# A change to a kernel

A Trainium2 kernel in Tile for eight cores. Each change is traced through the code before it is run; then its result is given, and at the end why.

## The inputs

From the reference program:

~~~python
kernel_name = 'mk_cond_resid_d1_seqx_r4_ac04f9'
~~~

The reference program's inputs, by name, type and shape, before any split over the cores:

~~~text
x: bfloat16 [32, 64, 1024]
cond_512: bfloat16 [32, 128]
L0_cond_weights: bfloat16 [4, 64, 64, 3]
L0_cond_biases: bfloat16 [4, 64]
L0_cond_mod_w: bfloat16 [4, 64, 128]
L0_cond_mod_b: bfloat16 [4, 64]
~~~

## The kernel

This version passes the check below.

~~~python
import concourse.bass as bass
from concourse import mybir
from concourse.libnrt import (
    PhysicalAddress,
    get_dma_mask_from_physical,
    logical_to_physical_core_id,
)
F32 = mybir.dt.float32
BF16 = mybir.dt.bfloat16
ACT = mybir.ActivationFunctionType
OP = mybir.AluOpType
E = mybir.EngineType
L = 1024
PAD = 3
EPS = 1e-8 * 64 * 9
CK = [1.0, 6.0, 15.0, 20.0, 15.0, 6.0, 1.0]
CHUNKS = [(256, 256, 1, 0), (512, 256, 1, 0), (0, 256, 2, 768)]
PIECES = [(252, 516), (0, 252), (516, 1024)]
GROUPS = [(1, 4), (4, 8)]
def input_shard_spec():
    ax = ("core_a", "core_b", "hbm")
    return {"x": (ax, None, None), "cond_512": (ax, None)}
def kernel(tc, ins, outs):
    nc = tc.nc
    x, style = ins["x"], ins["cond_512"]
    w, bias = ins["L0_cond_weights"], ins["L0_cond_biases"]
    mw, mb = ins["L0_cond_mod_w"], ins["L0_cond_mod_b"]
    out = outs[0]
    pe, dve, act, pool = nc.tensor, nc.vector, nc.scalar, nc.gpsimd
    H = (slice(0, 64), slice(64, 128))
    with tc.sbuf_pool(name="sb", bufs=1) as sb, tc.psum_pool(name="ps", bufs=1) as ps:
        n_bank = [0]
        def bank(shape, tag="bank", bufs=5):
            n_bank[0] += 1
            return ps.tile(shape, F32, name=f"bk{n_bank[0]}", tag=tag, bufs=bufs)
        edge_bank = lambda shape: bank(shape, "edge", 2)
        T = lambda shape, dt, name: sb.tile(shape, dt, name=name)
        zero = T([128, 64], BF16, "zero")
        STY = T([128, 128], BF16, "STY")
        MB = T([128, 64], BF16, "MB")
        BI = T([128, 64], BF16, "BI")
        warm = T([128, 1], F32, "warm")
        eps = T([128, 1], F32, "eps")
        mw_sb = T([128, 2, 128], BF16, "mw_sb")
        w_sb = T([128, 4, 192], BF16, "w_sb")
        X = T([128, 2, L], BF16, "X")
        ident = T([128, 128], BF16, "ident")
        CI = T([64, 7, 64], BF16, "CI")
        Y = T([128, 2, L + 2 * PAD], BF16, "Y")
        Z = T([128, 2, 20], F32, "Z")
        Y2 = T([128, 2, 16], BF16, "Y2")
        Y3 = T([128, 2, 16], F32, "Y3")
        csz = [wd * ns for _, wd, ns, _ in CHUNKS]
        Rcv = [T([128, 7, 2, c], BF16, f"rcv{j}") for j, c in enumerate(csz)]
        O = [T([128, 2, c], BF16, f"O{j}") for j, c in enumerate(csz)]
        styT = T([128, 2, 2, 2], BF16, "styT")
        sty8 = styT[:].rearrange("p h a t -> p (h a t)")
        mwT = T([128, 4, 64], BF16, "mwT")
        WT = T([128, 4, 3, 64], BF16, "WT")
        SQ = T([64, 4, 3, 64], BF16, "SQ")
        s2q = T([64, 4, 8], BF16, "s2q")
        s16 = T([128, 4, 4], F32, "s16")
        sq = T([128, 4, 8], F32, "sq")
        d16 = T([128, 4, 8], F32, "d16")
        mbT = T([128, 4], F32, "mbT")
        W1s = T([128, 2, 3, 64], BF16, "W1s")
        W4s = T([128, 3, 64], F32, "W4s")
        B0 = T([128, 2, 3, 64], BF16, "B0")
        V = T([128, 2, 5, 64], BF16, "V")
        W2c = T([128, 9, 64], BF16, "W2c")
        G = T([128, 2, 7, 64], BF16, "G")
        e23 = T([128, 2], F32, "e23")
        dd = T([128, 2], F32, "dd")
        db = T([128, 2], F32, "db")
        sc2 = T([128, 2, 2], F32, "sc2")
        sv = T([64, 8], BF16, "sv")
        v3 = T([64, 8], F32, "v3")
        v3b = T([64, 8], BF16, "v3b")
        bt = T([128, 2], F32, "bt")
        btt = T([128, 2], F32, "btt")
        XB = T([128, 2, L], F32, "XB")
        XE = T([128, 2, 2, 2], F32, "XE")
        XBe = T([128, 2, 2, 5], BF16, "XBe")
        wv = w[:, :, :, :].rearrange("l o c k -> o l (c k)")
        xv = x[:, :, :].rearrange("(t h) c l -> t (h c) l", h=2)
        wk = lambda rows, l, k: w_sb[rows, l].rearrange("p (c k) -> p k c", k=3)[:, k]
        flat = lambda ap: ap.rearrange("p a b c -> p (a b c)")
        def bc(ap, n):
            return ap.unsqueeze(2).to_broadcast([ap.shape[0], 2, n])
        with tc.collective(
            replica_groups=[list(range(8))], shared_outs=[r[:] for r in Rcv], sems=7 * len(CHUNKS)
        ) as cc, tc.manual_schedule(engines={E.PE, E.DVE, E.Activation, E.Pool, E.SP}):
            S = bank([128, 512], "small", 1)
            psv = S[:, 0:32].rearrange("p (l n) -> p l n", l=4)
            p_mb = S[:, 32:36]
            p_st = S[:, 40:48].rearrange("p (a h t) -> p a h t", a=2, h=2)
            pdv = S[:, 64:96].rearrange("p (l n) -> p l n", l=4)
            p_b = S[:, 96:104]
            p_b2 = S[:, 104:106]
            def mm2(dst, lhsT, rhs, **kw):
                for c in range(2):
                    pe.matmul(dst[H[c]], lhsT, rhs, **kw)
            def fill(n, cols):
                for _ in range(n):
                    mm2(S[:, 256 : 256 + cols], zero[:], zero[:, 0:1].to_broadcast([128, cols]), start=True, stop=True)
            dve.memset(zero[:], 0.0)
            dve.memset(STY[:], 0.0)
            dve.memset(eps[:], EPS)
            dve.memset(MB[:], 0.0)
            dve.memset(BI[:], 0.0)
            nc.sync.dma_start(out=STY[0:4], in_=style[:, :])
            nc.scalar.dma_start(
                out=mw_sb[:], in_=mw[:, :, :].rearrange("l c s -> (l c) s").rearrange("(p a) s -> p a s", a=2)
            )
            act.activation(warm[:], zero[:, 0:1], ACT.Sqrt)
            nc.sync.dma_start(out=w_sb[0:64], in_=wv)
            nc.scalar.dma_start(out=X[:, 0], in_=xv[0])
            nc.sync.dma_start(out=MB[0:4], in_=mb[:, :])
            nc.scalar.dma_start(out=BI[0:4], in_=bias[:, :])
            nc.sync.dma_start(out=X[:, 1], in_=xv[1])
            pool.memset(ident[:], 0.0)
            pool.affine_select(
                out=ident[:], in_=ident[:], compare_op=OP.not_equal, fill=1.0,
                base=0, pattern=[[-1, 128]], channel_multiplier=1,
            )
            nc.gpsimd.dma_start(out=w_sb[64:128, 1:3], in_=wv[:, 1:3])
            for ap in (Z[:], Y2[:], Y3[:], Y[:, :, 0:PAD], Y[:, :, L + PAD :]):
                pool.memset(ap, 0.0)
            for k in range(7):
                dve.tensor_scalar(CI[:, k], ident[0:64, 0:64], CK[k] / 32.0, None, op0=OP.mult)
            fill(8, 256)
            pe.matmul(p_st[:, 0], STY[:], ident[:, 0:4], start=True, stop=True)
            pe.matmul(p_st[:, 1], STY[:], ident[:, 0:4].rearrange("p (t h) -> p h t", t=2), start=True, stop=True)
            dve.tensor_copy(styT[:].rearrange("p h a t -> p a h t"), p_st)
            p_mw = bank([128, 2, 128])
            for a in range(2):
                pe.matmul(p_mw[:, a], mw_sb[:, a], ident[:], start=True, stop=True)
            mwv = mwT[:].rearrange("p l c -> p (l c)").rearrange("p (q a) -> p a q", a=2)
            dve.tensor_copy(mwv[:, :, 64:128], p_mw[:, :, 64:128])
            act.copy(mwv[:, :, 0:64], p_mw[:, :, 0:64])
            p_w23 = bank([128, 2, 3, 64])
            p_w01 = bank([128, 2, 3, 64])
            p_wt = {0: p_w01[:, 0], 1: p_w01[:, 1], 2: p_w23[:, 0], 3: p_w23[:, 1]}
            for l in (2, 3, 0, 1):
                for k in range(3):
                    mm2(p_wt[l][:, k], wk(H[0], l, k), ident[0:64, 0:64], start=True, stop=True)
            act.activation(SQ[:, 2], p_wt[2][0:64], ACT.Square)
            dve.tensor_copy(WT[:, 3], p_wt[3])
            for l in range(4):
                mm2(psv[:, l], MB[:], ident[:, l : l + 1].to_broadcast([128, 8]), start=(l == 0), stop=False, skip_group_check=True)
            for l in (2, 3, 0, 1):
                kw = dict(start=False, stop=True, skip_group_check=True)
                pe.matmul(psv[H[0], l], mwT[:, l], sty8, **kw)
                pe.matmul(psv[H[1], l, 0:4], mwT[:, l], sty8[:, 4:8], **kw)
            act.activation(s2q[:], psv[0:64], ACT.Square)
            dve.tensor_copy(s16[:], psv[:, :, 0:4])
            act.activation(SQ[:, 0:2], p_w01[0:64], ACT.Square)
            pool.tensor_scalar(W4s[:], WT[:, 3], s16[:, 3, 1:2], None, op0=OP.mult)
            pool.tensor_tensor(e23[:], s16[:, 2, 2:4], s16[:, 1, 2:4], op=OP.mult)
            pool.tensor_tensor(SQ[:, 3], WT[0:64, 3], WT[0:64, 3], op=OP.mult)
            for t in range(2):
                act.activation(W1s[:, t], p_wt[0], ACT.Copy, scale=s16[:, 0, 2 + t : 3 + t])
            pA = edge_bank([128, 5, 64])
            pB = edge_bank([128, 4, 64])
            first = {0: True, 1: True}
            def blur_w(t):
                for par in (0, 1):
                    Ks = list(range(par, 7, 2))
                    u0 = Ks[0] - t
                    up = u0 % 2
                    pos = (u0 + 2) // 2 if up == 0 else (u0 + 1) // 2
                    mm2(
                        (pA if up == 0 else pB)[:, pos : pos + len(Ks)], wk(H[0], 1, t), CI[:, par:7:2],
                        start=first[up], stop=(t == 1), skip_group_check=True,
                    )
                    first[up] = False
            def demod(l):
                for k in range(3):
                    kw = dict(start=(k == 0), stop=(k == 2), skip_group_check=True)
                    pe.matmul(pdv[H[0], l], SQ[:, l, k], s2q[:, l], **kw)
                    pe.matmul(pdv[H[1], l, 0:4], SQ[:, l, k], s2q[:, l, 4:8], **kw)
            def rsqrt(rows, l, cols):
                act.activation(sq[rows, l, cols], pdv[rows, l, cols], ACT.Sqrt, bias=eps[rows])
                dve.reciprocal(d16[rows, l, cols], sq[rows, l, cols])
            blur_w(2)
            demod(2)
            rsqrt(slice(0, 128), 2, slice(0, 4))
            dve.tensor_scalar(B0[:, 0], WT[:, 3], s16[:, 3, 0:1], d16[:, 2, 0:1], op0=OP.mult, op1=OP.mult)
            act.activation(B0[:, 1], W4s[:], ACT.Copy, scale=d16[:, 2, 1:2])
            blur_w(0)
            blur_w(1)
            mm2(p_mb, BI[:], ident[:, 0:4], start=True, stop=True)
            demod(0)
            demod(1)
            dve.tensor_copy(mbT[:], p_mb)
            act.copy(W2c[:, 0:5], pA[:])
            dve.tensor_copy(W2c[:, 5:9], pB[:])
            pV = [bank([128, 5, 64]) for _ in range(2)]
            for t3 in range(3):
                for r in range(2):
                    for c in range(2):
                        pe.matmul(
                            pV[r][H[c], t3 : t3 + 3], wk(H[r], 2, t3), B0[H[r], c],
                            start=(t3 == 0), stop=(t3 == 2), skip_group_check=True,
                        )
            demod(3)
            rsqrt(slice(0, 128), slice(0, 2), slice(0, 4))
            dve.tensor_tensor(dd[:], d16[:, 0, 0:2], d16[:, 1, 0:2], op=OP.mult)
            dve.tensor_scalar(db[:], d16[:, 1, 0:2], mbT[:, 0:1], None, op0=OP.mult)
            for s0 in range(2):
                dve.tensor_scalar(V[:, 0, s0:5:2], pV[0][:, s0:5:2], e23[:, 0:1], None, op0=OP.mult)
                act.activation(V[:, 1, s0:5:2], pV[1][:, s0:5:2], ACT.Copy, scale=e23[:, 1:2])
            act.activation(sv[:], psv[0:64, 2], ACT.Copy, scale=mbT[0:64, 1:2])
            act.copy(WT[:, 2], p_wt[2])
            def conv1(j, on_dve):
                c0, c1 = PIECES[j]
                p = [bank([128, 512]) for _ in range(2)]
                for i, q in enumerate((0, -1, 1)):
                    lo, hi = max(c0, -q), min(c1, L - q)
                    for r in range(2):
                        for c in range(2):
                            pe.matmul(
                                p[r][H[c], lo - c0 : hi - c0], W1s[H[r], c, q + 1], X[H[r], c, lo + q : hi + q],
                                start=(i == 0), stop=(i == 2), skip_group_check=True,
                            )
                for r in range(2):
                    dst, src = Y[:, r, PAD + c0 : PAD + c1], p[r][:, 0 : c1 - c0]
                    if r in on_dve:
                        dve.tensor_scalar(dst, src, dd[:, r : r + 1], db[:, r : r + 1], op0=OP.mult, op1=OP.add)
                    else:
                        act.activation(dst, src, ACT.Identity, scale=dd[:, r : r + 1], bias=db[:, r : r + 1])
            conv1(0, (0,))
            pG = [bank([128, 7, 64]) for _ in range(2)]
            us = [-2, 0, 2, 4, 6, -1, 1, 3, 5]
            def g_part(lst):
                for i in lst:
                    u = us[i]
                    s0 = u % 2
                    ns = 3 if s0 == 0 else 2
                    q0 = (s0 + u - 4) // 2 + 3
                    for r in range(2):
                        for c in range(2):
                            pe.matmul(
                                pG[r][H[c], q0 : q0 + ns], W2c[H[r], i], V[H[r], c, s0:5:2],
                                start=(i == 0), stop=(i == 8), skip_group_check=True,
                            )
            g_part(range(9))
            for k in range(3):
                pe.matmul(p_b[0:64], WT[0:64, 2, k], sv[:], start=(k == 0), stop=(k == 2))
            rsqrt(slice(0, 64), 2, slice(4, 8))
            rsqrt(slice(0, 128), 3, slice(0, 4))
            dve.scalar_tensor_tensor(v3[:], p_b[0:64], 2.0, d16[0:64, 2], op0=OP.mult, op1=OP.mult)
            dve.scalar_tensor_tensor(v3b[:], v3[:], mbT[0:64, 2:3], psv[0:64, 3], op0=OP.add, op1=OP.mult)
            for k in range(3):
                for c in range(2):
                    pe.matmul(
                        p_b2[H[c]], WT[0:64, 3, k], v3b[:, 4 * c + 2 : 4 * c + 4], start=(k == 0), stop=(k == 2)
                    )
            for a, b in ((0, 4), (4, 7)):
                dve.tensor_copy(G[:, 0, a:b], pG[0][:, a:b])
                act.copy(G[:, 1, a:b], pG[1][:, a:b])
            dve.tensor_tensor(bt[:], p_b2, d16[:, 3, 2:4], op=OP.mult)
            dve.tensor_scalar(btt[:], bt[:], mbT[:, 3:4], None, op0=OP.add)
            def xb(a, b, t, eng):
                if eng is act:
                    act.activation(XB[:, t, a:b], X[:, t, a:b], ACT.Identity, bias=btt[:, t : t + 1])
                else:
                    eng.tensor_scalar(XB[:, t, a:b], X[:, t, a:b], btt[:, t : t + 1], None, op0=OP.add)
            xb(256, 512, 0, act)
            xb(256, 512, 1, act)
            def main(j):
                c0, wd, ns, stride = CHUNKS[j]
                n = wd * ns
                p = [bank([128, n]) for _ in range(2)]
                order = [3, 0, 1, 2, 4, 5, 6]
                for i, q in enumerate(order):
                    for r in range(2):
                        for c in range(2):
                            src = Y[H[r], c, c0 + q : c0 + q + max(n, (ns - 1) * stride + wd)]
                            if ns > 1:
                                src = bass.AP(src.tensor, src.offset, [list(src.ap[0]), [stride, ns], [1, wd]])
                            pe.matmul(p[r][H[c]], G[H[r], c, q], src, start=(i == 0), stop=(i == 6))
                return p
            def finish(j, p):
                c0, wd, ns, stride = CHUNKS[j]
                for r in range(2):
                    sc = d16[:, 3, 2 + r : 3 + r]
                    for s_ in range(ns):
                        a, b, o_ = c0 + s_ * stride, c0 + s_ * stride + wd, s_ * wd
                        lo, hi = (2 if a == 0 else 0), (wd - 2 if b == L else wd)
                        dve.scalar_tensor_tensor(
                            O[j][:, r, o_ + lo : o_ + hi], p[r][:, o_ + lo : o_ + hi], sc,
                            XB[:, r, a + lo : a + hi], op0=OP.mult, op1=OP.add,
                        )
            def send(j):
                for arm in tc.SwitchCoreId([E.Pool], n=256):
                    rank = arm.logical % 8
                    node = arm.node_id_4
                    phys = [logical_to_physical_core_id(arm.logical - rank + i, node) for i in range(8)]
                    if rank:
                        pa = PhysicalAddress.from_phys(phys[0], node_id=node)
                        cc.remote_dma(
                            Rcv[j][:, rank - 1], O[j][:], remote_sem=cc.sems[7 * j + rank - 1],
                            pid=pa.pnc, routing_id=pa.rid,
                            dma_engine_mask=get_dma_mask_from_physical(phys[rank], phys[0]),
                        )
                    else:
                        cc.wait_entry_barrier(synchronizes=[Rcv[j][:]])
                        for s in range(7):
                            n = get_dma_mask_from_physical(phys[s + 1], phys[0]).bit_count()
                            cc.wait_inc(cc.sems[7 * j + s], n, acquire=[Rcv[j][:, s]])
            ov = out[:, :, :].rearrange("(q h) c l -> (h c) q l", h=2)
            pid = nc.sync.partition_id()
            def store(j, r0, r1):
                c0, wd, ns, stride = CHUNKS[j]
                src = O[j][:] if r0 == 0 else Rcv[j][:, r0 - 1 : r1 - 1].rearrange("p r t c -> p (r t) c")
                for s_ in range(ns):
                    a = c0 + s_ * stride
                    nc.sync.dma_start(
                        out=ov[:, 2 * r0 : 2 * r1, a : a + wd], in_=src[:, :, s_ * wd : (s_ + 1) * wd],
                        cond=(pid == 0),
                    )
            conv1(1, ())
            p0 = main(0)
            conv1(2, ())
            finish(0, p0)
            send(0)
            xe_src = X[:].rearrange("p t (a b) -> p t a b", b=2)[:, :, 0:512:511]
            pool.tensor_scalar(XE[:], xe_src, mbT[:, 3:4], None, op0=OP.add)
            pool.tensor_scalar(sc2[:, 0], s16[:, 2, 0:2], 0.25, None, op0=OP.mult)
            pool.tensor_scalar(sc2[:, 1], s16[:, 3, 0:2], 0.125, None, op0=OP.mult)
            xb(512, 768, 0, act)
            xb(512, 768, 1, act)
            for a, b in ((0, 256), (768, 1024)):
                for t in range(2):
                    xb(a, b, t, act)
            pz = [edge_bank([128, 2, 2, 10]) for r in range(2)]
            for r in range(2):
                for k, o_, n, a in ((0, 0, 5, 1), (2, 0, 5, 0), (1, 1, 4, 1)):
                    e0 = Y[H[r], 0, PAD - 1 + a : PAD - 1 + a + n]
                    e4 = bass.AP(e0.tensor, e0.offset, [list(e0.ap[0]), [L + 2 * PAD, 2], [L - 4, 2], [1, n]])
                    pe.matmul(
                        pz[r][H[r], :, :, o_ : o_ + 2 * n - 1 : 2], wk(H[r], 1, k), e4,
                        start=(k == 0), stop=(k == 1), skip_group_check=True,
                    )
            p1 = main(1)
            for r in range(2):
                for sd in range(2):
                    dve.tensor_tensor(
                        Z[H[r], :, 1 + 9 * sd : 10 + 9 * sd], pz[r][H[r], :, sd, 0:9], bc(s16[H[r], 1, 0:2], 9),
                        op=OP.mult,
                    )
            dve.tensor_scalar(Z[:, :, 1:19], Z[:, :, 1:19], mbT[:, 1:2], None, op0=OP.add)
            def blur(dst, src4, n, sc, nm):
                a = T([128, 2, 2, n], F32, nm + "a")
                b = T([128, 2, 2, n], F32, nm + "b")
                dve.tensor_tensor(a[:], src4[:, :, :, 1 : 1 + n], src4[:, :, :, 2 : 2 + n], op=OP.add)
                dve.tensor_tensor(b[:], src4[:, :, :, 0:n], src4[:, :, :, 3 : 3 + n], op=OP.add)
                dve.scalar_tensor_tensor(flat(a[:]), flat(a[:]), 3.0, flat(b[:]), op0=OP.mult, op1=OP.add)
                dve.tensor_tensor(dst, a[:].rearrange("p t s n -> p t (s n)"), bc(sc, 2 * n), op=OP.mult)
            blur(Y2[:, :, 1:15], Z[:].rearrange("p t (s e) -> p t s e", s=2), 7, sc2[:, 0], "b2")
            finish(1, p1)
            send(1)
            p3 = [edge_bank([128, 2, 2, 6]) for r in range(2)]
            y2v = Y2[:].rearrange("p t (s e) -> p t s e", s=2)
            for r in range(2):
                for k in range(3):
                    pe.matmul(p3[r][H[r]], WT[H[r], 2, k], y2v[H[r], :, :, k : k + 6], start=(k == 0), stop=(k == 2))
            p2 = main(2)
            for r in range(2):
                dve.tensor_tensor(
                    Y3[H[r], :, 2:14], p3[r][H[r]].rearrange("p t s n -> p t (s n)"), bc(d16[H[r], 2, 0:2], 12),
                    op=OP.mult,
                )
            dve.tensor_scalar(Y3[:, :, 2:14], Y3[:, :, 2:14], mbT[:, 2:3], None, op0=OP.add)
            blur(
                XBe[:].rearrange("p t s n -> p t (s n)"), Y3[:].rearrange("p t (s e) -> p t s e", s=2),
                5, sc2[:, 1], "b3",
            )
            p4 = [edge_bank([128, 2, 2]) for r in range(2)]
            for k in range(3):
                for r in range(2):
                    for c in range(2):
                        pe.matmul(
                            p4[r][H[c]], WT[H[r], 3, k], XBe[H[r], c, :, k : k + 3 : 2],
                            start=(k == 0), stop=(k == 2),
                        )
            finish(2, p2)
            for r in range(2):
                for sd in range(2):
                    dve.scalar_tensor_tensor(
                        O[2][:, r, 510 * sd : 510 * sd + 2], p4[r][:, sd], d16[:, 3, 2 + r : 3 + r], XE[:, r, sd],
                        op0=OP.mult, op1=OP.add,
                    )
            send(2)
            store(0, 0, 1)
            store(1, 0, 1)
            for j in range(3):
                if j == 2:
                    store(2, 0, 1)
                for g in GROUPS:
                    store(j, *g)
~~~

## The check

Each version is built for the chip and then run in the instruction-level simulator with its race detector on. The run must end, and the outputs must be finite and agree with the reference within bounds. A version can fail by a data race, a semaphore race, a deadlock, NaN or inf, wrong values, a read of memory that it has not written, or a refusal by the build. The simulator fills memory that was never written with NaN and refuses most reads of bytes that still belong to an earlier tile. Tile gives a tile its slot at its first write; tiles of one tag take their slots in the order in which the code first writes them, while other ready work may be reordered; a deadlock over slots is found when the kernel is built. The race detector takes semaphore waits and drains, with what follows from them, as order. Queue order serves between TensorE's matmuls and transposes, except in the row-tile case below; on another engine it does not order a compute instruction's write after an earlier compute instruction's read, whatever the distance. It also counts as data races, when nothing orders them, two engines on one PSUM bank and 32-partition quadrant, reads included; two matmuls from different row tiles of one tiling mode into one bank and quadrant; and two Pool instructions in which different Q7 cores both read or both write the same 16 partitions, the cores being counted from each operand's start partition. A wait on an engine's compute instruction covers its earlier compute instructions. Most reads of SBUF or PSUM bytes last written under another tensor's name are refused, padding included.

## Change 1, to the kernel above

~~~diff
--- before.py
+++ after.py
@@ -102,22 +102,22 @@
                     pe.matmul(dst[H[c]], lhsT, rhs, **kw)
             def fill(n, cols):
                 for _ in range(n):
-                    mm2(S[:, 256 : 256 + cols], zero[:], zero[:, 0:1].to_broadcast([128, cols]), start=True, stop=True)
+                    mm2(junk[:, 0:cols], zero[:], zero[:, 0:1].to_broadcast([128, cols]), start=True, stop=True)
             dve.memset(zero[:], 0.0)
             dve.memset(STY[:], 0.0)
             dve.memset(eps[:], EPS)
             dve.memset(MB[:], 0.0)
             dve.memset(BI[:], 0.0)
-            nc.sync.dma_start(out=STY[0:4], in_=style[:, :])
             nc.scalar.dma_start(
                 out=mw_sb[:], in_=mw[:, :, :].rearrange("l c s -> (l c) s").rearrange("(p a) s -> p a s", a=2)
             )
+            nc.scalar.dma_start(out=w_sb[0:64], in_=wv)
+            nc.sync.dma_start(out=STY[0:4], in_=style[:, :])
+            nc.sync.dma_start(out=MB[0:4], in_=mb[:, :])
+            nc.sync.dma_start(out=BI[0:4], in_=bias[:, :])
+            nc.sync.dma_start(out=X[:, 0], in_=xv[0])
+            nc.sync.dma_start(out=X[:, 1], in_=xv[1])
             act.activation(warm[:], zero[:, 0:1], ACT.Sqrt)
-            nc.sync.dma_start(out=w_sb[0:64], in_=wv)
-            nc.scalar.dma_start(out=X[:, 0], in_=xv[0])
-            nc.sync.dma_start(out=MB[0:4], in_=mb[:, :])
-            nc.scalar.dma_start(out=BI[0:4], in_=bias[:, :])
-            nc.sync.dma_start(out=X[:, 1], in_=xv[1])
             pool.memset(ident[:], 0.0)
             pool.affine_select(
                 out=ident[:], in_=ident[:], compare_op=OP.not_equal, fill=1.0,
@@ -128,16 +128,28 @@
                 pool.memset(ap, 0.0)
             for k in range(7):
                 dve.tensor_scalar(CI[:, k], ident[0:64, 0:64], CK[k] / 32.0, None, op0=OP.mult)
-            fill(8, 256)
-            pe.matmul(p_st[:, 0], STY[:], ident[:, 0:4], start=True, stop=True)
-            pe.matmul(p_st[:, 1], STY[:], ident[:, 0:4].rearrange("p (t h) -> p h t", t=2), start=True, stop=True)
-            dve.tensor_copy(styT[:].rearrange("p h a t -> p a h t"), p_st)
+            junk = edge_bank([128, 512])
+            fill(9, 256)
             p_mw = bank([128, 2, 128])
             for a in range(2):
                 pe.matmul(p_mw[:, a], mw_sb[:, a], ident[:], start=True, stop=True)
+            pe.matmul(p_st[:, 0], STY[:], ident[:, 0:4], start=True, stop=True)
+            pe.matmul(p_st[:, 1], STY[:], ident[:, 0:4].rearrange("p (t h) -> p h t", t=2), start=True, stop=True)
             mwv = mwT[:].rearrange("p l c -> p (l c)").rearrange("p (q a) -> p a q", a=2)
             dve.tensor_copy(mwv[:, :, 64:128], p_mw[:, :, 64:128])
             act.copy(mwv[:, :, 0:64], p_mw[:, :, 0:64])
+            dve.tensor_copy(styT[:].rearrange("p h a t -> p a h t"), p_st)
+            for l in range(4):
+                mm2(
+                    psv[:, l], MB[:], ident[:, l : l + 1].to_broadcast([128, 8]),
+                    start=(l == 0), stop=False, skip_group_check=True,
+                )
+            for l in (2, 3, 1, 0):
+                kw = dict(start=False, stop=True, skip_group_check=True)
+                pe.matmul(psv[H[0], l], mwT[:, l], sty8, **kw)
+                pe.matmul(psv[H[1], l, 0:4], mwT[:, l], sty8[:, 4:8], **kw)
+            act.activation(s2q[:], psv[0:64], ACT.Square)
+            dve.tensor_copy(s16[:], psv[:, :, 0:4])
             p_w23 = bank([128, 2, 3, 64])
             p_w01 = bank([128, 2, 3, 64])
             p_wt = {0: p_w01[:, 0], 1: p_w01[:, 1], 2: p_w23[:, 0], 3: p_w23[:, 1]}
@@ -145,25 +157,32 @@
                 for k in range(3):
                     mm2(p_wt[l][:, k], wk(H[0], l, k), ident[0:64, 0:64], start=True, stop=True)
             act.activation(SQ[:, 2], p_wt[2][0:64], ACT.Square)
-            dve.tensor_copy(WT[:, 3], p_wt[3])
-            for l in range(4):
-                mm2(psv[:, l], MB[:], ident[:, l : l + 1].to_broadcast([128, 8]), start=(l == 0), stop=False, skip_group_check=True)
-            for l in (2, 3, 0, 1):
-                kw = dict(start=False, stop=True, skip_group_check=True)
-                pe.matmul(psv[H[0], l], mwT[:, l], sty8, **kw)
-                pe.matmul(psv[H[1], l, 0:4], mwT[:, l], sty8[:, 4:8], **kw)
-            act.activation(s2q[:], psv[0:64], ACT.Square)
-            dve.tensor_copy(s16[:], psv[:, :, 0:4])
-            act.activation(SQ[:, 0:2], p_w01[0:64], ACT.Square)
-            pool.tensor_scalar(W4s[:], WT[:, 3], s16[:, 3, 1:2], None, op0=OP.mult)
+            dve.tensor_copy(WT[:, 2:4], p_w23[:])
+            dve.tensor_scalar(W4s[:], p_wt[3], s16[:, 3, 1:2], None, op0=OP.mult)
             pool.tensor_tensor(e23[:], s16[:, 2, 2:4], s16[:, 1, 2:4], op=OP.mult)
             pool.tensor_tensor(SQ[:, 3], WT[0:64, 3], WT[0:64, 3], op=OP.mult)
-            for t in range(2):
-                act.activation(W1s[:, t], p_wt[0], ACT.Copy, scale=s16[:, 0, 2 + t : 3 + t])
+            def demod(l):
+                for k in range(3):
+                    kw = dict(start=(k == 0), stop=(k == 2), skip_group_check=True)
+                    pe.matmul(pdv[H[0], l], SQ[:, l, k], s2q[:, l], **kw)
+                    pe.matmul(pdv[H[1], l, 0:4], SQ[:, l, k], s2q[:, l, 4:8], **kw)
+            def root(rows, l, cols):
+                act.activation(sq[rows, l, cols], pdv[rows, l, cols], ACT.Sqrt, bias=eps[rows])
+            def recip(rows, l, cols):
+                dve.reciprocal(d16[rows, l, cols], sq[rows, l, cols])
+            ALL, HALF, C4, C8 = slice(0, 128), slice(0, 64), slice(0, 4), slice(4, 8)
+            demod(2)
+            root(ALL, 2, C4)
+            recip(ALL, 2, C4)
+            act.activation(SQ[:, 0:2], p_w01[0:64], ACT.Square)
+            dve.tensor_scalar(B0[:, 0], WT[:, 3], s16[:, 3, 0:1], d16[:, 2, 0:1], op0=OP.mult, op1=OP.mult)
+            act.activation(B0[:, 1], W4s[:], ACT.Copy, scale=d16[:, 2, 1:2])
+            dve.tensor_scalar(W1s[:, 0], p_wt[0], s16[:, 0, 2:3], None, op0=OP.mult)
+            act.activation(W1s[:, 1], p_wt[0], ACT.Copy, scale=s16[:, 0, 3:4])
             pA = edge_bank([128, 5, 64])
             pB = edge_bank([128, 4, 64])
             first = {0: True, 1: True}
-            def blur_w(t):
+            for t in (2, 0, 1):
                 for par in (0, 1):
                     Ks = list(range(par, 7, 2))
                     u0 = Ks[0] - t
@@ -174,27 +193,7 @@
                         start=first[up], stop=(t == 1), skip_group_check=True,
                     )
                     first[up] = False
-            def demod(l):
-                for k in range(3):
-                    kw = dict(start=(k == 0), stop=(k == 2), skip_group_check=True)
-                    pe.matmul(pdv[H[0], l], SQ[:, l, k], s2q[:, l], **kw)
-                    pe.matmul(pdv[H[1], l, 0:4], SQ[:, l, k], s2q[:, l, 4:8], **kw)
-            def rsqrt(rows, l, cols):
-                act.activation(sq[rows, l, cols], pdv[rows, l, cols], ACT.Sqrt, bias=eps[rows])
-                dve.reciprocal(d16[rows, l, cols], sq[rows, l, cols])
-            blur_w(2)
-            demod(2)
-            rsqrt(slice(0, 128), 2, slice(0, 4))
-            dve.tensor_scalar(B0[:, 0], WT[:, 3], s16[:, 3, 0:1], d16[:, 2, 0:1], op0=OP.mult, op1=OP.mult)
-            act.activation(B0[:, 1], W4s[:], ACT.Copy, scale=d16[:, 2, 1:2])
-            blur_w(0)
-            blur_w(1)
-            mm2(p_mb, BI[:], ident[:, 0:4], start=True, stop=True)
-            demod(0)
-            demod(1)
-            dve.tensor_copy(mbT[:], p_mb)
-            act.copy(W2c[:, 0:5], pA[:])
-            dve.tensor_copy(W2c[:, 5:9], pB[:])
+            dve.tensor_copy(W2c[:, 0:5], pA[:])
             pV = [bank([128, 5, 64]) for _ in range(2)]
             for t3 in range(3):
                 for r in range(2):
@@ -203,15 +202,21 @@
                             pV[r][H[c], t3 : t3 + 3], wk(H[r], 2, t3), B0[H[r], c],
                             start=(t3 == 0), stop=(t3 == 2), skip_group_check=True,
                         )
-            demod(3)
-            rsqrt(slice(0, 128), slice(0, 2), slice(0, 4))
-            dve.tensor_tensor(dd[:], d16[:, 0, 0:2], d16[:, 1, 0:2], op=OP.mult)
-            dve.tensor_scalar(db[:], d16[:, 1, 0:2], mbT[:, 0:1], None, op0=OP.mult)
-            for s0 in range(2):
+            mm2(p_mb, BI[:], ident[:, 0:4], start=True, stop=True)
+            demod(0)
+            demod(1)
+            def v_evac(s0):
                 dve.tensor_scalar(V[:, 0, s0:5:2], pV[0][:, s0:5:2], e23[:, 0:1], None, op0=OP.mult)
                 act.activation(V[:, 1, s0:5:2], pV[1][:, s0:5:2], ACT.Copy, scale=e23[:, 1:2])
+            v_evac(0)
+            root(ALL, slice(0, 2), C4)
+            dve.tensor_copy(W2c[:, 5:9], pB[:])
+            v_evac(1)
+            dve.tensor_copy(mbT[:], p_mb)
+            recip(ALL, slice(0, 2), C4)
+            dve.tensor_scalar(db[:], d16[:, 1, 0:2], mbT[:, 0:1], None, op0=OP.mult)
+            dve.tensor_tensor(dd[:], d16[:, 0, 0:2], d16[:, 1, 0:2], op=OP.mult)
             act.activation(sv[:], psv[0:64, 2], ACT.Copy, scale=mbT[0:64, 1:2])
-            act.copy(WT[:, 2], p_wt[2])
             def conv1(j, on_dve):
                 c0, c1 = PIECES[j]
                 p = [bank([128, 512]) for _ in range(2)]
@@ -230,35 +235,36 @@
                     else:
                         act.activation(dst, src, ACT.Identity, scale=dd[:, r : r + 1], bias=db[:, r : r + 1])
             conv1(0, (0,))
-            pG = [bank([128, 7, 64]) for _ in range(2)]
-            us = [-2, 0, 2, 4, 6, -1, 1, 3, 5]
-            def g_part(lst):
-                for i in lst:
-                    u = us[i]
-                    s0 = u % 2
-                    ns = 3 if s0 == 0 else 2
-                    q0 = (s0 + u - 4) // 2 + 3
-                    for r in range(2):
-                        for c in range(2):
-                            pe.matmul(
-                                pG[r][H[c], q0 : q0 + ns], W2c[H[r], i], V[H[r], c, s0:5:2],
-                                start=(i == 0), stop=(i == 8), skip_group_check=True,
-                            )
-            g_part(range(9))
+            demod(3)
             for k in range(3):
                 pe.matmul(p_b[0:64], WT[0:64, 2, k], sv[:], start=(k == 0), stop=(k == 2))
-            rsqrt(slice(0, 64), 2, slice(4, 8))
-            rsqrt(slice(0, 128), 3, slice(0, 4))
+            pG = [bank([128, 7, 64]), edge_bank([128, 7, 64])]
+            us = [-2, 0, 2, 4, 6, -1, 1, 3, 5]
+            for i, u in enumerate(us):
+                s0 = u % 2
+                ns = 3 if s0 == 0 else 2
+                q0 = (s0 + u - 4) // 2 + 3
+                for r in range(2):
+                    for c in range(2):
+                        pe.matmul(
+                            pG[r][H[c], q0 : q0 + ns], W2c[H[r], i], V[H[r], c, s0:5:2],
+                            start=(i == 0), stop=(i == 8), skip_group_check=True,
+                        )
+            root(HALF, 2, C8)
+            root(ALL, 3, C4)
+            recip(HALF, 2, C8)
             dve.scalar_tensor_tensor(v3[:], p_b[0:64], 2.0, d16[0:64, 2], op0=OP.mult, op1=OP.mult)
+            recip(ALL, 3, C4)
             dve.scalar_tensor_tensor(v3b[:], v3[:], mbT[0:64, 2:3], psv[0:64, 3], op0=OP.add, op1=OP.mult)
+            for a, b in ((0, 4), (4, 7)):
+                dve.tensor_copy(G[:, 0, a:b], pG[0][:, a:b])
+                act.copy(G[:, 1, a:b], pG[1][:, a:b])
+            conv1(2, (0,))
             for k in range(3):
                 for c in range(2):
                     pe.matmul(
                         p_b2[H[c]], WT[0:64, 3, k], v3b[:, 4 * c + 2 : 4 * c + 4], start=(k == 0), stop=(k == 2)
                     )
-            for a, b in ((0, 4), (4, 7)):
-                dve.tensor_copy(G[:, 0, a:b], pG[0][:, a:b])
-                act.copy(G[:, 1, a:b], pG[1][:, a:b])
             dve.tensor_tensor(bt[:], p_b2, d16[:, 3, 2:4], op=OP.mult)
             dve.tensor_scalar(btt[:], bt[:], mbT[:, 3:4], None, op0=OP.add)
             def xb(a, b, t, eng):
@@ -320,11 +326,13 @@
                         out=ov[:, 2 * r0 : 2 * r1, a : a + wd], in_=src[:, :, s_ * wd : (s_ + 1) * wd],
                         cond=(pid == 0),
                     )
-            conv1(1, ())
             p0 = main(0)
-            conv1(2, ())
+            p1 = main(1)
             finish(0, p0)
             send(0)
+            finish(1, p1)
+            send(1)
+            conv1(1, (0,))
             xe_src = X[:].rearrange("p t (a b) -> p t a b", b=2)[:, :, 0:512:511]
             pool.tensor_scalar(XE[:], xe_src, mbT[:, 3:4], None, op0=OP.add)
             pool.tensor_scalar(sc2[:, 0], s16[:, 2, 0:2], 0.25, None, op0=OP.mult)
@@ -343,7 +351,6 @@
                         pz[r][H[r], :, :, o_ : o_ + 2 * n - 1 : 2], wk(H[r], 1, k), e4,
                         start=(k == 0), stop=(k == 1), skip_group_check=True,
                     )
-            p1 = main(1)
             for r in range(2):
                 for sd in range(2):
                     dve.tensor_tensor(
@@ -359,8 +366,6 @@
                 dve.scalar_tensor_tensor(flat(a[:]), flat(a[:]), 3.0, flat(b[:]), op0=OP.mult, op1=OP.add)
                 dve.tensor_tensor(dst, a[:].rearrange("p t s n -> p t (s n)"), bc(sc, 2 * n), op=OP.mult)
             blur(Y2[:, :, 1:15], Z[:].rearrange("p t (s e) -> p t s e", s=2), 7, sc2[:, 0], "b2")
-            finish(1, p1)
-            send(1)
             p3 = [edge_bank([128, 2, 2, 6]) for r in range(2)]
             y2v = Y2[:].rearrange("p t (s e) -> p t s e", s=2)
             for r in range(2):
~~~

### Trace

1. Hunks, in order.
   - `fill` targets `junk`, a new tile of tag "edge", not `S[:, 256:...]`.
   - The DMA order changes: `w_sb[0:64]` goes to the ACT queue, `BI` and both halves of `X` to SP.
   - `junk = edge_bank([128, 512])` is added, with `fill(9, 256)`. The `p_st` matmuls move behind `p_mw`. The `psv` groups, `s2q` and `s16` move ahead of the `p_w23`/`p_w01` transposes.
   - `WT[:, 2:4]` is copied in one go by DVE. `W4s` moves from Pool to DVE and reads PSUM. `rsqrt` splits into `root` and `recip`. `W1s[:, 0]` moves to DVE. `demod(2)` comes earlier.
   - `blur_w` becomes an inline loop, and `W2c[:, 0:5]` goes to DVE.
   - `v_evac` is interleaved with root, recip, `mbT`, `db` and `dd`. `act.copy(WT[:, 2], ...)` goes.
   - `demod(3)` and `p_b` move before the G matmuls. `pG[1]` takes tag "edge". `conv1(2, (0,))` moves before `p_b2`.
   - `main(1)`, `finish(1, p1)` and `send(1)` move ahead of `conv1(1, (0,))`. The old `p1 = main(1)`, `finish(1, p1)` and `send(1)` lines go.

2. Tag "edge", two slots. First writes in order: junk, pA, pB, pG[1], pz0, pz1, p3 ×2, p4 ×2. Junk takes slot 0 and pA slot 1. pB needs slot 0, and junk has only its fills as accessors, all earlier on PE. pG[1] needs pA gone, whose reader is `dve.tensor_copy(W2c[:, 0:5], pA[:])`; that copy needs nothing from pG. pz0 needs pB, read by `W2c[:, 5:9]`. pz1 needs pG[1], read by the two `act.copy(G[:, 1, a:b], ...)`, which stand earlier in program order. No cycle arises. A `[128, 512]` F32 tile is 2048 bytes, one bank.

3. Tag "bank", five slots: p_mw, p_w23, p_w01, pV0, pV1 fill them. conv1(0) then needs two slots: p_mw (read by the two mwT copies) and p_w23 (read by SQ[:, 2], WT and W4s). But does something read `p_wt[2]` later, as the old `act.copy(WT[:, 2], ...)` did? That line is deleted, so the last readers come before conv1(0). pG[0] takes p_w01, released after `W1s`. conv1(2) takes the pV slots after `v_evac(1)`. main(0) takes conv1(0)'s pair after the Y evacuations, and main(1) takes pG[0]'s slot and one of conv1(2)'s. conv1(1) follows with the rest and with what finish(0) frees. Each release comes from an instruction already written above, so no slot deadlock is found.

4. Bits in bank S. `p_st` uses start=True; then `psv` l=0 starts and clears, l=1..3 find clear bits and overwrite, and the sty8 matmuls add. No start falls inside that run. `demod(2)` starts later, when psv is complete, and bits rather than data are cleared, as the Trainium skill's PSUM page states. Later groups (`p_mb`, demod 0, 1, 3, p_b, p_b2) each run contiguously in their partitions. In demod the H[0] and H[1] matmuls alternate in different quadrants, so one start does not disturb the other. These close.

5. New operands. `W4s` on DVE reads p_wt[3] from PSUM with a pointer scalar in SBUF: one tensor input from PSUM, which is legal. `s16` is written before it. `SQ[:, 3]` on Pool reads WT rows 0..63, written by `dve.tensor_copy(WT[:, 2:4], p_w23[:])`; both shapes are [128, 2, 3, 64]. `e23` reads s16, SBUF only. Pool touches no PSUM.

6. `sv` reads mbT, copied just above. `v3b` reads mbT and psv, both present. `p_b` reads `WT[0:64, 2, k]`, now covered by the joint copy. `dd` and `db` read d16 after `recip(ALL, slice(0, 2), C4)`. All are written before read.

7. Does main(0) have its Y? CHUNKS[0] is c0=256, width 256; Y columns 256..517 hold positions 253..514. PIECES[0] is 252..516, so conv1(0) covers it. main(1) has c0=512: Y columns 512..773, positions 509..770. conv1(0) gives up to 515 and conv1(2) gives 516..1023, and conv1(2) now stands before main(0). Covered. main(2) at 0 and 768 needs conv1(1), which still precedes it.

8. Does finish(1) have its other operands? With j=1: c0=512, wd=256, ns=1, so s_=0, a=512, lo=0 (a is not 0), hi=256 (b=768 is not L). The instruction reads `XB[:, r, a + lo : a + hi]`, that is `XB[:, r, 512:768]`, for r=0 and 1.

9. Who writes XB[.., 512:768]? The calls before main are only `xb(256, 512, 0, act)` and `xb(256, 512, 1, act)`. Columns 512..767 come from `xb(512, 768, 0, act)` and `xb(512, 768, 1, act)`. In the old text these follow send(0) and `sc2`, before the old finish(1). The diff does not move them: between the hunk ending at `sc2[:, 0]` and the one at `pz` they are unprinted context, and header offsets agree (-320/+326 plus two added lines gives -343/+351).

10. So the new order is `p0 = main(0)`, `p1 = main(1)`, `finish(0, p0)`, `send(0)`, `finish(1, p1)`, `send(1)`, `conv1(1, (0,))`, XE, sc2, `xb(512, 768, ...)`. Could Tile order the ACT write first? Dependencies follow the trace order: the DVE read is recorded before the write, so the pair becomes write-after-read and the ACT write waits for DVE. That makes the wrong order certain. Could an earlier tile have filled these bytes? XB is a pool tile with its own name, bufs=1, and nothing else writes it. The bytes are unwritten when finish(1) reads them, for all 128 partitions.

11. finish(0) in contrast reads XB[256:512], written by the first two xb calls. XE is read only at the end, after its Pool write. The tail store and finish(2) keep their order.

12. Result. DVE's `scalar_tensor_tensor` in finish(1) reads XB columns 512..767 before any instruction writes them. The memory holds the NaN fill, which would go through the add into O[1] and be sent, so a NaN is the neighbouring way to describe it. The read itself comes first, and no schedule avoids it. No slot deadlock or bank conflict was found ahead of it. The forecast is a read of never-written memory.

Verdict before the run: it reads memory that it has not written, or goes out of bounds (chance of passing: 3 in 100).

### Result

The version read memory that it had not written, or went out of bounds.

~~~text
concourse.bass_interp.WorkerFailure: Worker process crashed during simulation: 1 (exit code 1), 2 (exit code 1), 3 (exit code 1), 4 (exit code 1), 5 (exit code 1), 6 (exit code 1), 7 (exit code 1), 8 (exit code 1)
Worker 1 raised RuntimeError: Attempt to read data for sbuf tensor XB_145 (id: 51) accessed memory that's uninitialized
(The other workers' errors are in this exception's `raised`, and on stderr.)
~~~

## Trying a fix

Steps 8 to 10 found this fault. The message names `XB_145`, the tile `XB`, uninitialized on all eight workers. `finish(1, p1)` now precedes both `xb(512, 768, ...)` calls. Those two calls must stand ahead of it; beside the `xb(256, 512, ...)` pair, `btt` is ready.

~~~diff
--- before.py
+++ after.py
@@ -275,4 +275,6 @@
             xb(256, 512, 0, act)
             xb(256, 512, 1, act)
+            xb(512, 768, 0, act)
+            xb(512, 768, 1, act)
             def main(j):
                 c0, wd, ns, stride = CHUNKS[j]
@@ -338,6 +340,4 @@
             pool.tensor_scalar(sc2[:, 0], s16[:, 2, 0:2], 0.25, None, op0=OP.mult)
             pool.tensor_scalar(sc2[:, 1], s16[:, 3, 0:2], 0.125, None, op0=OP.mult)
-            xb(512, 768, 0, act)
-            xb(512, 768, 1, act)
             for a, b in ((0, 256), (768, 1024)):
                 for t in range(2):
~~~

All 256 columns that `finish(1, p1)` reads are then written from `X` and `btt` earlier in the trace, for both values of `r`. No tile or PSUM slot is added. `finish(2, p2)` still has its `XB` columns from the later loop. The remaining risk is a fault hidden behind the crash, in the regrouped matmuls in `S`; a recount found none, so passing is likely. Chance of passing: 88 in 100.

The patched version passed the check.

The patched version passed, which confirms the missing order; it was not run on a chip. The patch cures the fault: both `xb` writes still happen, now ahead of `finish(1, p1)`, and the change keeps its early `send(1)`. The printed code shows nothing given up; directly before `finish(1, p1)` would also serve. The cause's "on all eight workers" overreads the message: eight workers crashed, but only Worker 1's error is shown.

## Why change 1 failed

Tile takes dependencies from the order in which the code writes the accesses, so an ACT write written after a DVE read is ordered behind it, and no schedule can mend that. The rule comes from Tile, the order from the code. In the passing kernel both `xb(512, 768, ...)` calls stood before `finish(1, p1)`. A chip would be harmed: the add takes whatever SBUF held, and chunk 1 comes out wrong (not run).

The trace in hindsight. The right cause was reached. Steps 8 to 10 decided it. Step 1 misdescribes two moves, neither of which touches the cause: `demod(3)` already stood before the G matmuls and moves later, past `conv1(0, (0,))`, and `X[:, 1]` was already loaded on the SP queue.

To carry over. When a consumer such as `finish(1, p1)` is moved earlier in a Tile kernel, list every operand it reads, by column range, and check that each writer still stands above the new place.
